# A change to a kernel

A Trainium2 kernel in raw Bass. Each change is traced through the code before it is run; then its result is given, and at the end why.

## The inputs

From the reference program:

~~~python
kernel_name = 'mk_seq_postln_d1_jaxref_r8_8279a6'
~~~

The reference program's inputs, by name, type and shape:

~~~text
L0_attn_hidden_states: float32 [8, 512, 256]
L0_attn_Wq: float32 [256, 256]
L0_attn_Wk: float32 [256, 256]
L0_attn_Wv: float32 [256, 256]
L0_attn_Wo: float32 [256, 256]
L0_attn_Wg1: float32 [8, 256]
L0_attn_Wg2: float32 [256, 8]
L0_attn_o_norm_weight: float32 [8]
L0_ffn_shared_w1: float32 [2, 256, 176]
L0_ffn_shared_b1: float32 [2, 176]
L0_ffn_shared_w2: float32 [2, 176, 256]
L0_ffn_shared_b2: float32 [2, 256]
L0_ffn_routed_w1: float32 [16, 256, 176]
L0_ffn_routed_b1: float32 [16, 176]
L0_ffn_routed_w2: float32 [16, 176, 256]
L0_ffn_routed_b2: float32 [16, 256]
L0_ffn_centroids: float32 [16, 256]
L0_ffn_bias: float32 [16]
~~~

## The kernel

This version passes the check below. Parts that the changes do not touch are left out, as marked.

~~~python
from contextlib import ExitStack
import concourse.bass as bass
from concourse import mybir
from concourse.alu_op_type import AluOpType as ALU
ACT = mybir.ActivationFunctionType
AX = mybir.AxisListType
F32 = mybir.dt.float32
F16 = mybir.dt.float16
BF16 = mybir.dt.bfloat16
I32 = mybir.dt.int32
P = 128
B, S, D = 8, 512, 256
H, HD = 32, 8
CHUNK, TOPK = 32, 4
NCH = S // CHUNK
NT = S // P
KT = D // P
CPT = P // CHUNK
KORDER = (0, 1, 3, 2)
HG = 4
NG = H // HG
SLOTS = 4
HW = 64
CR = SLOTS * HD
QW = D + D + D + HD
NE, NS, DF, KR = 16, 2, 176, 4
FS, FR = NS * DF, NE * DF
NSH = 3
CHUNKS = [(0, P), (P, P), (2 * P, FS - 2 * P)] + [(FS + P * i, P) for i in range(FR // P)]
NC = len(CHUNKS)
SCALE = HD ** -0.5
BIG = 1e30
PAD = -3e38
CHOSEN = 3e38
TOPW = NCH + 5
UNIT = 2.0 ** 15
OFF = 2.0 ** 15
ROOT = 0x5F3759DF
MOFF = {3: 0, 2: 512, 0: 896, 1: 1024}
POFF = {0: 0, 1: 512, 3: 896, 2: 1024}
SW = 1280
NU = 5
TU = NG * NU
RING = 2
PAIRS = ((0, 1, 0, 1, 0), (2, 1, 0, 2, 1), (0, 1, 2, 0, 1), (2, 0, 1, 2, 1))
BACK = ((2, 2, 2, 2, 2), (3, 3, 3, 3, 3), (3, 2, 4, 3, 3), (3, 3, 3, 3, 2))
C_FIRST, C_TOPK, C_MAX, C_BIAS = (0, 3), (3, 11), (11, 23), (23, 25)
MAX_STEPS = 2
MU = TU // MAX_STEPS
MC = (C_MAX[1] - C_MAX[0]) // MAX_STEPS
DEALT = [(c, part) for c in range(MC) for part in range(8)]
def dealt(u):
    return DEALT[u * len(DEALT) // MU:(u + 1) * len(DEALT) // MU]
C_ID, C_COS, C_SIN, C_AVG, C_BM, C_GM, C_SM, C_ONW, C_RB, C_B1 = 0, 128, 144, 160, 164, 180, 244, 308, 309, 325
C_W = C_B1 + NC
H_ID, H_IND, H_W = 0, 128, 192
G_ID, G_CQ, G_W = 0, 128, 256
ROW_G1 = 64
GP = 2 * NE + NS
def build(nc, xT_d, x_d, wa_d, wg2_d, wo_d, w1_d, w2_d, cent_d, b2_d, cf_d, ch_d, cg_d, one_d, out_d):
    with ExitStack() as ctx:
        def sb(name, shape, dt=F32):
            return ctx.enter_context(nc.sbuf_tensor(name, shape, dt))
        def sem(name):
            return ctx.enter_context(nc.semaphore(name))
        W1 = sb("W1", [P, 2, KT, FS + FR], F16)
        W2 = sb("W2", [P, 2, NC, D], F16)
        WA = sb("WA", [P, KT, QW])
        WO = sb("WO", [P, KT, D])
        CENT = sb("CENT", [P, 2, KT, NE], F16)
        ROWS = sb("ROWS", [P, FR], F16)
        WG2 = ROWS[ROW_G1:ROW_G1 + HD, 0:2 * D].bitcast(F32)
        onehot = ROWS[0:GP, :]
        CF = sb("CF", [P, C_W])
        CH = sb("CH", [P, H_W], F16)
        CG = sb("CG", [P, G_W], BF16)
        xT = sb("xT", [P, KT, S])
        UK = sb("UK", [P, 6144])
        UQ = sb("UQ", [P, HG * SW])
        EK = UK[:, 0:4096].bitcast(F16).rearrange("p (t h w) -> p t h w", t=NT, h=H)
        rot = UK[:, 4096:6144].rearrange("p (t c) -> p t c", t=NT)
        EQ = UQ[:, 0:4096].bitcast(F16).rearrange("p (t h w) -> p t h w", t=NT, h=H)
        PT = (UK[:, 0:HG * SW].rearrange("p (h w) -> p h w", h=HG),
              UQ[:, :].rearrange("p (h w) -> p h w", h=HG))
        ropeb = sb("ropeb", [P, 2 * D])
        KB = ropeb[:, :].rearrange("p (k d) -> p k d", k=KT)
# ... lines 87 to 99 left out
        CM = sb("CM", [P, H, SW // CHUNK])
# ... lines 101 to 112 left out
        CENTF = er[:, 0:KT, :]
# ... lines 114 to 120 left out
        GR = sb("GR", [P, S])
# ... lines 122 to 127 left out
        PS = ctx.enter_context(nc.psum_tensor("PS", [P, 8, 512], F32))
        PSH = PS[:, :, :].bitcast(F16)
        BK_H, BK_G, BK_Y = 4, 5, 6
        BK_PV, BK_OT = 4, 5
# ... lines 132 to 203 left out
        s_high = sem("s_high")
# ... lines 205 to 208 left out
        def settled_wait(eng, which, count):
            if not isinstance(count, int):
                count = eng.to_reg(count)
                eng.wait_ge(s_one, 1)
            eng.wait_ge(which, count)
        block = ctx.enter_context(nc.Block())
        NCONST = 10
# ... lines 216 to 232 left out
            def load_xT(b):
                sp.dma_start(xT[:, :, :], xT_d[bass.ds(b, 1)].rearrange("o (k p) s -> p (o k) s", p=P)).then_inc(s_xT, 16)
            def load_x(b):
                settled_wait(sp, pool_v, (b + 1) * NG + 1)
                sp.dma_start(x[:, :, :], x_d[bass.ds(b, 1)].rearrange("o (t p) d -> p (o t) d", p=P)).then_inc(s_x, 16)
            def store(b):
                settled_wait(sp, dve_out, (b + 1) * NT)
                sp.dma_start(out_d[bass.ds(b, 1)].rearrange("o (t p) d -> p (o t) d", p=P), x1n[:, :, :]).then_inc(s_out, 16)
# ... lines 241 to 253 left out
        def _(pe):
# ... lines 255 to 259 left out
            def project_v(b, j):
                if j == 0:
                    pe.wait_ge(s_xT, 16 * b + 16)
                for k in range(KT):
                    pe.matmul(PS[:, BK_Y + j // 2, (j % 2) * D:(j % 2 + 1) * D], xT[:, k, j * P:(j + 1) * P],
                              WA[:, k, 2 * D:3 * D], start=(k == 0), stop=(k == KT - 1))
            def project_qk(b, j):
                for k in range(KT):
                    mm = pe.matmul(PS[:, j, :], xT[:, k, j * P:(j + 1) * P], WA[:, k, 0:2 * D],
                                   start=(k == 0), stop=(k == KT - 1))
                mm.then_inc(pe_proj, 1)
            def project(b, first, last):
                for j in range(first, last):
                    project_v(b, j)
                    project_qk(b, j)
            def rank_rows(b):
                pe.wait_ge(act_v, 2 * b + 2)
                for k in range(KT):
                    mm = pe.matmul(PS[ROW_G1:ROW_G1 + HD, BK_Y, :], WA[:, k, 3 * D:QW], xT[:, k, :], start=(k == 0),
                                   stop=(k == KT - 1), tile_position=(0, ROW_G1))
                mm.then_inc(pe_g1, 1)
            def transpose_q(b, first, last):
                for m in range(KT):
                    for j in range(first, last):
                        mm = pe.transpose(PS[:, m, j * P:(j + 1) * P], rot[:, j, m * P:(m + 1) * P], ident)
                    if last == NT:
                        mm.then_inc(pe_qT, 1)
            def chunk_means(b, first, last):
                for j in range(first, last):
                    for m in range(KT):
                        mm = pe.matmul(PS[:, BK_Y + 1, D + m * NCH + j * CPT:D + m * NCH + (j + 1) * CPT],
                                       rot[:, j, D + m * P:D + (m + 1) * P], avg, start=True, stop=True)
                if last == NT:
                    mm.then_inc(pe_km, 1)
            def chunk_gates(b):
                pe.wait_ge(act_qT, (b + 1) * KT)
                pe.wait_ge(dve_kb, (b + 1) * KT)
                for j, bank in ((1, 3), (2, 0), (3, 1)):
                    for m in range(KT):
                        mm = pe.matmul(PS[:, bank, m * D:(m + 1) * D], qT[:, m, j * P:(j + 1) * P], KB[:, m, :],
                                       start=True, stop=True)
                    mm.then_inc(pe_gate, 1)
            def stack(E, bank, g, done):
                for j in range(NT):
                    for pr in range(2):
                        mm = pe.transpose(PSH[:, bank, pr * S + j * P:pr * S + (j + 1) * P],
                                          E[:, j, bass.ds(g * HG + 2 * pr, 2), :].rearrange("p h w -> p (h w)"), identh)
                mm.then_inc(done, 1)
# ... lines 308 to 326 left out
            def x1_transpose(m):
                pe.wait_ge(dve_ln, (m + 1) * NT)
                for k in range(KT):
                    for j in range(NT):
                        mm = pe.transpose(PS[:, 4 + k, j * P:(j + 1) * P], x1n[:, j, k * P:(k + 1) * P], ident)
                    mm.then_inc(pe_x1T, 1)
            def router(m):
                pe.wait_ge(dve_z, 2 * m + 1)
                pe.wait_ge(act_x1T, (m + 1) * KT)
                pe.wait_ge(dve_x1T, (m + 1) * KT)
                pe.wait_ge(act_g1, min(m + 2, B) if isinstance(m, int) else m + 2)
                for j in range(NT):
                    for n, (k, a, c) in enumerate((k, a, c) for k in range(KT) for a, c in ((0, 0), (0, 1), (1, 0))):
                        mm = pe.matmul(PS[:, BK_Y, j * NE:(j + 1) * NE], x1T[:, a, k, j * P:(j + 1) * P], CENT[:, c, k, :],
                                       start=(n == 0), stop=(n == 3 * KT - 1))
                mm.then_inc(pe_rt, 1)
            def gate_rows(m):
                settled_wait(pe, dve_g, m + 1)
                for j in range(NT):
                    mm = pe.transpose(PSH[0:GP, BK_Y + 1, j * P:(j + 1) * P], gsp[:, j, :], identh)
                mm.then_inc(pe_gT, 1)
            def open_outputs(m):
                pe.wait_ge(act_gT, m + 1)
                for j in range(NT):
                    for e in range(2):
                        pe.matmul(PS[:, BK_Y + j // 2, (j % 2) * D:(j % 2 + 1) * D], gTp[:, j * P:(j + 1) * P], B2[:, e, :],
                                  start=(j % 2 == 0 and e == 0), stop=False, skip_group_check=True)
            def hidden_cols(c):
                return CHUNKS[c] if isinstance(c, int) else (FS + (c - NSH) * P, P)
            def up(m, c, part):
                f0, w = hidden_cols(c)
                if part == 0:
                    pe.wait_ge(act_h, m * NC + c + 1)
                for n in (2 * part, 2 * part + 1):
                    k, (a, e) = n // 3, ((0, 0), (0, 1), (1, 0))[n % 3]
                    mm = pe.matmul(PS[0:w, BK_H, :], W1[:, a, k, bass.ds(f0, w)], x1T[:, e, k, :],
                                   start=(n == 0), stop=(n == 5))
                if part == 2 and isinstance(c, int) and c < NSH:
                    mm.then_inc(pe_h, 1)
            def gate_of(m, c):
                pe.wait_ge(dve_h, m * (NC - NSH) + c - NSH + 1)
                pe.matmul(PS[:, BK_G, :], onehot[:, bass.ds((c - NSH) * P, P)], gTp, start=True, stop=True).then_inc(pe_h, 1)
            def down(m, c, j):
# ... lines 370 to 373 left out
                for a, e in ((0, 0), (0, 1), (1, 0)):
                    last = isinstance(c, int) and c == NC - 1 and (a, e) == (1, 0)
                    slot = c % 2 if isinstance(c, int) else None
                    mm = pe.matmul(PS[:, BK_Y + j // 2, (j % 2) * D:(j % 2 + 1) * D],
# ... lines 378 to 381 left out
            def turn(b, m, more):
# ... lines 383 to 390 left out
                pe.wait_ge(dve_rope, (b + 1) * NT)
                chunk_means(b, 2, NT)
                transpose_q(b, 2, NT)
                if m is not None:
                    up(m, 0, 1)
                    up(m, 0, 2)
                chunk_gates(b)
                if m is not None:
                    gate_rows(m)
                    for part in range(3):
                        up(m, 1, part)
                    open_outputs(m)
                    for j in range(NT):
                        down(m, 0, j)
                    for part in range(3):
                        up(m, 2, part)
                    for j in range(NT):
                        down(m, 1, j)
                if m is None:
                    pe.wait_ge(act_w, 6)
                    pe.wait_ge(dve_w, 7)
                pe.wait_ge(act_g1, b + 1)
                settled_wait(pe, dve_gm, b * 3 + 1)
                with pe.Fori(0, NG // 2) as i:
                    for u in range(2):
                        n = b * NG + i * 2 + u
                        if m is not None:
                            c = Routed(i * 2 + C_TOPK[0] + u, u + C_TOPK[0])
                            for part in range(3):
                                up_r(m, c, part)
                            gate_of(m, c.value)
                        if u == 0:
                            pe.wait_ge(pool_e, (b + 1) * NT + 1)
                        pe.wait_ge(act_kz, 2 * n + 1)
                        stack(EK, 2, i * 2 + u, pe_ek)
                        pe.wait_ge(act_eq, n + 1)
                        stack(EQ, 3, i * 2 + u, pe_eq)
                        if m is not None:
                            for j in range(NT):
                                down_r(m, c.before(), j)
                if m is None:
                    pe.wait_ge(s_init, 3)
                settled_wait(pe, dve_gm, (b + 1) * 3)
                with pe.Fori(0, MAX_STEPS) as i:
                    for u in range(MU):
                        if u == 1:
                            pe.wait_ge(act_kz, (b + 1) * 2 * NG + 1)
                            pe.wait_ge(act_eq, (b + 1) * NG + 1)
                        pe.wait_ge(dve_cm, b * TU + i * MU + u + 1)
                        score_unit(i * (NG // MAX_STEPS) + u // NU, u % RING, u % NU, False)
                        for cc, part in dealt(u) if m is not None else ():
                            c = Routed(i * MC + C_MAX[0] + cc, cc + C_MAX[0])
                            if part < 3:
                                up_r(m, c, part)
                            elif part == 3:
                                gate_of(m, c.value)
                            else:
                                down_r(m, c.before(), part - 4)
                if m is not None:
                    for part in range(3):
                        up(m, NC - 2, part)
                pe.wait_ge(dve_cm, (b + 1) * TU + RING)
                for j in range(NT):
                    mm = pe.matmul(PS[:, j // 2, (j % 2) * D:(j % 2 + 1) * D], g1T[:, j * P:(j + 1) * P], WG2,
                                   start=True, stop=True, tile_position=(ROW_G1, 0))
                    if j % 2:
                        mm.then_inc(pe_g, 1)
                def restack(j):
                    settled_wait(pe, dve_bias, b * NT + j + 1)
                    if j >= 2:
                        pe.wait_ge(act_eq2, b * 2 * NT + 2 * (j - 1))
                    elif j == 1:
                        pe.wait_ge(act_eg, 2 * b + 2)
                    for n in range(2):
                        for pr in range(8):
                            mm = pe.transpose(PSH[:, (2, 0)[j % 2] + n, pr * P:(pr + 1) * P],
                                              EQ[:, j, 16 * n + 2 * pr:16 * n + 2 * pr + 2, :].rearrange("p h w -> p (h w)"), identh)
                        mm.then_inc(pe_eq2, 1)
                def late_down(c):
                    for j in range(NT):
                        down(m, c, j)
                if m is not None:
                    gate_of(m, NC - 2)
                restack(0)
                if m is not None:
                    late_down(NC - 3)
                    for part in range(3):
                        up(m, NC - 1, part)
                restack(1)
                if m is not None:
                    gate_of(m, NC - 1)
                restack(2)
                restack(3)
                if m is not None:
                    late_down(NC - 2)
                settled_wait(pe, act_eq2, (b + 1) * 2 * NT)
                def unit(g, gs, d):
                    pe.wait_ge(act_p, b * TU + g * NU + d + 1 + RING - BACK[gs][d])
                    if gs == 1 and d == 0 and m is not None:
                        pe.wait_ge(dve_z, 2 * m + 3)
                    score_unit(g, PAIRS[gs][d], d, True)
                def outputs(g, gs, n):
                    t = KORDER[n]
                    pe.wait_ge(pool_p, (b * NG + g) * NT + n + 1)
                    if n == 0:
                        pe.wait_ge(pool_v, b * NG + g + 1 + 1)
                        pe.wait_ge(dve_o, b * NG + g + 1)
                    o, w = POFF[t], S - P * t
                    for hh in range(HG):
                        mm = pe.matmul(PS[32 * hh:32 * hh + HD + 1, BK_PV, t * P:S], vst[:, gs % 2, t, hh, :], PT[gs % 2][:, hh, o:o + w],
                                       start=(n == 0), stop=(n == NT - 1), skip_group_check=True, tile_position=(0, 32 * hh))
                    if n == NT - 1:
                        mm.then_inc(pe_pv, 1)
                def to_tokens(g):
                    n = b * NG + g
                    pe.wait_ge(dve_o, n + 1 + 1)
                    pe.wait_ge(dve_otok, n + 1)
                    for j in range(NT):
                        mm = pe.transpose(PS[:, BK_OT, j * P:(j + 1) * P], osb[:, j * P:(j + 1) * P], ident)
                    mm.then_inc(pe_oT, 1)
                def group(g, gs):
                    for d in range(3):
                        unit(g, gs, d)
                    if gs > 1:
                        to_tokens(g - 2)
                    for t in range(NT):
                        outputs(g - 1, gs - 1, t)
                        if t + 3 < NU:
                            unit(g, gs, t + 3)
                for d in range(NU):
                    unit(0, 0, d)
                    if d == 1 and m is not None:
                        late_down(NC - 1)
                group(1, 1)
                with pe.Fori(0, NG // 2 - 1) as i:
                    for u in range(2):
                        group(i * 2 + 2 + u, 2 + u)
                if more:
                    pe.wait_ge(act_p, (b + 1) * TU + RING - 1)
                    project_v(b + 1, 0)
                to_tokens(NG - 2)
                for t in range(NT):
                    outputs(NG - 1, NG - 1, t)
                if more:
                    pe.wait_ge(act_p, (b + 1) * TU + RING)
                    project_qk(b + 1, 0)
                to_tokens(NG - 1)
                if more:
                    project(b + 1, 1, NT - 1)
                pe.wait_ge(dve_on, (b + 1) * (NG // 2))
                for k in range(KT):
                    for j in range(NT):
                        mm = pe.transpose(PS[:, 4 + k, j * P:(j + 1) * P], eg[:, j, k * P:(k + 1) * P], ident)
                    mm.then_inc(pe_aT, 1)
                pe.wait_ge(act_aT, (b + 1) * KT)
                for j in range(NT):
                    for k in range(KT):
                        mm = pe.matmul(PS[:, 4 + j // 2, (j % 2) * D:(j % 2 + 1) * D], aT[:, k, j * P:(j + 1) * P],
                                       WO[:, k, :], start=(k == 0), stop=(k == KT - 1))
                    if j % 2:
                        mm.then_inc(pe_att, 1)
                if more:
                    project(b + 1, NT - 1, NT)
            class Routed:
                def __init__(self, value, static):
                    self.value, self.slot = value, static % 2
                def before(self):
                    r = Routed(self.value - 1, 0)
                    r.slot = 1 - self.slot
                    return r
            def up_r(m, c, part):
                up(m, c.value, part)
            def down_r(m, c, j):
                if j == 0:
                    pe.wait_ge(pool_hp, m * NC + c.value + 3)
                for a, e in ((0, 0), (0, 1), (1, 0)):
                    mm = pe.matmul(PS[:, BK_Y + j // 2, (j % 2) * D:(j % 2 + 1) * D], hp[:, c.slot, a, j * P:(j + 1) * P],
                                   W2[:, e, bass.ds(c.value, 1), :].rearrange("p o n -> p (o n)"), start=False, stop=False,
                                   skip_group_check=True)
                if j == NT - 1:
                    mm.then_inc(pe_y, 1)
            project(0, 0, NT)
            turn(0, None, True)
            with pe.Fori(1, B - 1) as b:
                turn(b, b - 1, True)
            turn(B - 1, B - 2, False)
            m = B - 1
            x1_transpose(m)
            router(m)
            for c in (0, 1):
                for part in range(3):
                    up(m, c, part)
            gate_rows(m)
            open_outputs(m)
            for c in range(2, NC + 2):
                if c < NC:
                    for part in range(3):
                        up(m, c, part)
                    if c >= NSH:
                        gate_of(m, c)
                for j in range(NT):
                    down(m, c - 2, j)
        @block.scalar
        def _(act):
            for credit in (act_kz, act_eq, act_h):
                act.sem_inc(credit, 1)
            act.wait_ge(s_const, 16 * (NCONST - 1))
            nc.scalar.activation(hr[:, 1, 0:1], CF[:, 0:1], ACT.Exp).then_inc(act_p, RING)
            for n in range(2):
                act.wait_ge(s_w[n], 16)
                nc.scalar.activation(W1[:, 0, n, :], (UK, UQ)[n][:, 0:FS + FR], ACT.Copy).then_inc(act_w, 1)
            def high_w2(n):
                c0, c1 = ((0, 13), (13, NC))[n]
                act.wait_ge(s_w[n + 2], 16)
                src = qf if n == 0 else kz[0][:, :, :].rearrange("p a s -> p (a s)").bitcast(F32)
                nc.scalar.activation(W2[:, 0, c0:c1, :].rearrange("p c n -> p (c n)"), src[:, 0:(c1 - c0) * D],
                                     ACT.Copy).then_inc(act_w, 1)
            def relu(m, c, slot):
                w = CHUNKS[c][1] if isinstance(c, int) else P
                act.wait_ge(pe_h, m * NC + c + 1)
                act.wait_ge(pool_hp, m * NC + c + 1)
                bias = b1[0:w, c:c + 1] if isinstance(c, int) else b1[:, bass.ds(c, 1)]
                nc.scalar.activation(hr[0:w, slot, :], PS[0:w, BK_H, :], ACT.Relu, bias=bias).then_inc(act_h, 1)
            def high(m, c, slot):
                w = CHUNKS[c][1] if isinstance(c, int) else P
                if isinstance(c, int) and c < NSH:
                    act.wait_ge(act_h, m * NC + c + 2)
                else:
                    act.wait_ge(dve_h, m * (NC - NSH) + c - NSH + 2)
                act.wait_ge(pe_y, m * NC + c + 1)
                nc.scalar.activation(hp[0:w, slot, 0, :], hr[0:w, slot, :], ACT.Copy).then_inc(s_high, 1)
            def chunks(m, first, last):
                for c in range(first, last):
                    relu(m, c, c % 2)
                    high(m, c, c % 2)
            def x1T_parts(m):
                for k in range(KT):
                    act.wait_ge(pe_x1T, m * KT + k + 1)
                    if k == 0:
                        act.wait_ge(pe_y, m * NC + 2)
                    nc.scalar.activation(x1T[:, 0, k, :], PS[:, 4 + k, :], ACT.Copy).then_inc(act_x1T, 1)
            def route(m):
                act.wait_ge(pe_rt, m + 1)
                nc.scalar.activation(er[:, :, :].rearrange("p t e -> p (t e)"), PS[:, BK_Y, 0:NT * NE], ACT.Exp,
                                     scale=-1.0).then_inc(act_rt, 1)
            def gate_rows(m):
                act.wait_ge(pe_gT, m + 1)
                nc.scalar.activation(gTp, PSH[0:GP, BK_Y + 1, 0:S], ACT.Copy).then_inc(act_gT, 1)
            def stack_high(b, first, last):
                for j in range(first, last):
                    act.wait_ge(dve_rope, b * NT + j + 1)
                    if j == 0:
                        act.wait_ge(pe_pv, b * NG + 2)
                    for E, c0, s0, step in ((EQ, 0, 0, 1), (EK, D, 0, 2)):
                        src = rot[:, j, c0:c0 + D].rearrange("p (h d) -> p h d", h=H).unsqueeze(2).to_broadcast([P, H, 2, HD])
                        dst = E[:, j, :, 0:CR].rearrange("p h (s d) -> p h s d", s=SLOTS)[:, :, s0:s0 + step + 1:step, :]
                        nc.scalar.activation(dst, src, ACT.Copy).then_inc(act_e, 1)
            def copy_v(b):
                for i in range(2):
                    act.wait_ge(pe_proj, b * NT + 2 * i + 2)
                    if i == 0:
                        act.wait_ge(dve_x1, 2 * b + 1)
                    nc.scalar.activation(v[:, 2 * i:2 * i + 2, :].rearrange("p t d -> p (t d)"), PS[:, BK_Y + i, :],
                                         ACT.Copy).then_inc(act_v, 1)
            def turn(b, m, more):
                act.wait_ge(pe_g1, b + 1)
                nc.scalar.activation(g1T, PS[ROW_G1:ROW_G1 + HD, BK_Y, :], ACT.Copy).then_inc(act_g1, 1)
                if m is not None:
                    x1T_parts(m)
                stack_high(b, 2, 3)
                if m is not None:
                    route(m)
                for k in range(KT):
                    act.wait_ge(pe_qT, b * KT + k + 1)
                    nc.scalar.activation(qT[:, k, :], PS[:, k, :], ACT.Copy).then_inc(act_qT, 1)
                stack_high(b, 3, NT)
                if m is not None:
                    chunks(m, 0, 1)
                if m is not None:
                    gate_rows(m)
                    chunks(m, 1, C_FIRST[1])
                with act.Fori(0, NG // 2) as i:
                    for u in range(2):
                        n = b * NG + i * 2 + u
                        if m is not None:
                            c = i * 2 + C_TOPK[0] + u
                            relu(m, c, (C_TOPK[0] + u) % 2)
                        act.wait_ge(pe_ek, n + 1)
                        for h in range(2):
                            nc.scalar.activation(kz[h][64 * h:64 * h + 64, bass.ds(i * 4 + u * 2, 2), :],
                                                 PSH[64 * h:64 * h + 64, 2, :].rearrange("p (a s) -> p a s", a=2),
                                                 ACT.Copy).then_inc(act_kz, 1)
                        act.wait_ge(pe_eq, n + 1)
                        nc.scalar.activation(qET[:, bass.ds(i * 4 + u * 2, 2), :],
                                             PSH[:, 3, :].rearrange("p (a s) -> p a s", a=2), ACT.Copy).then_inc(act_eq, 1)
                if m is not None:
                    with act.Fori(0, MAX_STEPS) as i:
                        for u in range(MC):
                            c = i * MC + C_MAX[0] + u
                            relu(m, c, (C_MAX[0] + u) % 2)
                            high(m, c, (C_MAX[0] + u) % 2)
                for i in range(2):
                    act.wait_ge(pe_g, 2 * b + i + 1)
                    nc.scalar.activation(eg[:, 2 * i:2 * i + 2, :].rearrange("p t d -> p (t d)"), PS[:, i, :], ACT.Exp,
                                         scale=-1.0).then_inc(act_eg, 1)
                act.wait_ge(pe_mx, (b + 1) * TU + 1)
                for j in range(NT):
                    if m is not None and j == 0:
                        relu(m, NC - 2, NC % 2)
                    for n in range(2):
                        act.wait_ge(pe_eq2, (b * NT + j) * 2 + n + 1)
                        nc.scalar.activation(qET[:, 8 * n:8 * n + 8, j * P:(j + 1) * P],
                                             PSH[:, (2, 0)[j % 2] + n, :].rearrange("p (a s) -> p a s", a=8),
                                             ACT.Copy).then_inc(act_eq2, 1)
                    if m is not None and j == 1:
                        relu(m, NC - 1, (NC - 1) % 2)
                        high(m, NC - 2, NC % 2)
                if m is not None:
                    high(m, NC - 1, (NC - 1) % 2)
                def probabilities(g, gs):
                    for d in range(NU):
                        act.wait_ge(pe_sc, b * TU + g * NU + d + 1)
                        if d == 0:
                            act.wait_ge(pe_pv, b * NG + g + 1)
                        bank = (0, 2, BK_Y)[PAIRS[gs][d]]
                        src = PS[:, bank:bank + 2, :].rearrange("p a c -> p (a c)")
                        if d < HG:
                            dst = PT[gs % 2][:, d, 0:1024]
                        else:
                            dst = PT[gs % 2][:, :, 1024:SW]
                            src = src.rearrange("p (h c) -> p h c", h=HG)
                        nc.scalar.activation(dst, src, ACT.Exp, scale=SCALE).then_inc(act_p, 1)
                probabilities(0, 0)
                probabilities(1, 1)
                with act.Fori(0, NG // 2 - 1) as i:
                    for u in range(2):
                        probabilities(i * 2 + 2 + u, 2 + u)
                for k in range(KT):
                    act.wait_ge(pe_aT, b * KT + k + 1)
                    nc.scalar.activation(aT[:, k, :], PS[:, 4 + k, :], ACT.Copy).then_inc(act_aT, 1)
                if more:
                    stack_high(b + 1, 0, 2)
                    copy_v(b + 1)
            copy_v(0)
            high_w2(0)
            act.wait_ge(dve_w, 2)
            stack_high(0, 0, 2)
            high_w2(1)
            nc.scalar.activation(CENT[:, 0], CENTF[:, :, :], ACT.Copy).then_inc(act_w, 1)
            nc.scalar.activation(B2[:, 0, :], B2F, ACT.Copy).then_inc(act_w, 1)
            turn(0, None, True)
            with act.Fori(1, B - 1) as b:
                turn(b, b - 1, True)
            turn(B - 1, B - 2, False)
            m = B - 1
            x1T_parts(m)
            route(m)
            chunks(m, 0, 2)
            gate_rows(m)
            chunks(m, 2, NSH)
            for c in range(NSH, NC):
                relu(m, c, c % 2)
        @block.gpsimd
        def _(pool):
            for credit in (pool_v, pool_e):
                pool.sem_inc(credit, 1)
            pool.sem_inc(pool_hp, 2)
            zero = pool.to_reg(0.0)
            whole = lambda t: t[:, :, :].rearrange("p a s -> p (a s)").bitcast(F32)
            nc.gpsimd.memset(whole(kz[1]), 0.0).then_inc(s_one, 1)
            nc.gpsimd.memset(hp[:, :, :, :], 0.0)
            nc.gpsimd.memset(vst[:, :, :, :, HD:HD + 1], 1.0).then_inc(s_init, 1)
            pool.drain()
            pool.wait_ge(dve_w, 2)
            def low(m, c, slot):
                w = CHUNKS[c][1] if isinstance(c, int) else P
                pool.wait_ge(s_high, m * NC + c + 1)
                nc.gpsimd.tensor_tensor(hp[0:w, slot, 1, :], hr[0:w, slot, :], hp[0:w, slot, 0, :],
                                        ALU.subtract).then_inc(pool_hp, 1)
            def turn(b, m):
                settled_wait(pool, pe_pv, b * NG + 2)
                nc.gpsimd.memset(EQ[:, :, :, CR:HW].bitcast(F32), 0.0)
                nc.gpsimd.memset(EK[:, :, :, CR + NCH:HW].bitcast(F32), 0.0)
                for j in range(NT):
                    nc.gpsimd.tensor_scalar(EK[:, j, :, CR:CR + NCH], ind[:, j:j + 1, :].to_broadcast([P, H, NCH]),
                                            1.0, 0.0, ALU.mult, ALU.add)
                    for n, (E, c0, hi, lo, step) in enumerate(((EQ, 0, 0, 2, 1), (EK, D, 0, 1, 2))):
                        pool.wait_ge(act_e, (b * NT + j) * 2 + n + 1)
                        src = rot[:, j, c0:c0 + D].rearrange("p (h d) -> p h d", h=H).unsqueeze(2).to_broadcast([P, H, 2, HD])
                        e4 = E[:, j, :, 0:CR].rearrange("p h (s d) -> p h s d", s=SLOTS)
                        ins = nc.gpsimd.tensor_tensor(e4[:, :, lo:lo + step + 1:step, :], src,
                                                      e4[:, :, hi:hi + step + 1:step, :], ALU.subtract)
                    ins.then_inc(pool_e, 1)
                if m is None:
                    pool.drain()
                    pool.wait_ge(dve_w, 4)
                    nc.gpsimd.memset(whole(kz[0])[HW:P], 0.0).then_inc(s_init, 1)
                    pool.drain()
                if m is not None:
                    for c in range(*C_FIRST):
                        low(m, c, c % 2)
                    for (first, last), steps in ((C_TOPK, NG // 2), (C_MAX, MAX_STEPS)):
                        n = (last - first) // steps
                        pool.drain()
                        with pool.Fori(0, steps) as i:
                            for u in range(n):
                                low(m, i * n + first + u, (first + u) % 2)
                    for c in range(*C_BIAS):
                        low(m, c, c % 2)
                def stage(g, gs):
                    settled_wait(pool, pe_pv, b * NG + g + 1)
                    vg = v[:, :, bass.ds(g * HG * HD, HG * HD)].rearrange("p t (h d) -> p t h d", h=HG)
                    ones = vst[:, gs % 2, :, :, HD:HD + 1].to_broadcast([P, NT, HG, HD])
                    nc.gpsimd.tensor_tensor(vst[:, gs % 2, :, :, 0:HD], vg, ones, ALU.mult).then_inc(pool_v, 1)
                def causal(g, gs):
                    for n, t in enumerate(KORDER):
                        if n in (0, 3):
                            settled_wait(pool, act_p, b * TU + g * NU + (HG if n == 0 else NU) + RING)
                        block = PT[gs % 2][:, :, POFF[t]:POFF[t] + P]
                        nc.gpsimd.affine_select(block, block, [[0, HG], [1, P]], ALU.is_ge, zero, base=0,
                                                channel_multiplier=-1).then_inc(pool_p, 1)
# ... lines 812 to 827 left out
        def _(dve):
# ... lines 829 to 840 left out
            def low_w2(n):
                c0, c1 = ((0, 13), (13, NC))[n]
                dve.wait_ge(act_w, n + 3)
                src = qf if n == 0 else kz[0][:, :, :].rearrange("p a s -> p (a s)").bitcast(F32)
                nc.vector.tensor_tensor(W2[:, 1, c0:c1, :].rearrange("p c n -> p (c n)"), src[:, 0:(c1 - c0) * D],
                                        W2[:, 0, c0:c1, :].rearrange("p c n -> p (c n)"), ALU.subtract).then_inc(dve_w, 1)
            def link(ins):
                dve.drain()
                return ins
            def gated(m, c, slot, split=False):
                dve.wait_ge(pe_h, m * NC + c + 1)
                dve.wait_ge(act_h, m * NC + c + 2)
                nc.vector.tensor_tensor(hr[:, slot, :], hr[:, slot, :], PS[:, BK_G, :], ALU.mult).then_inc(dve_h, 1)
                if split:
                    dve.drain()
                    dve.wait_ge(pe_y, m * NC + c + 1)
                    nc.vector.tensor_copy(hp[:, slot, 0, :], hr[:, slot, :]).then_inc(s_high, 1)
            def root_guess(n):
                a, y, t = ms[:, 0:n], ry[:, 0:n], rt[:, 0:n]
                link(nc.vector.tensor_scalar(t.bitcast(I32), a.bitcast(I32), 1, None, ALU.logical_shift_right))
                link(nc.vector.tensor_scalar(y.bitcast(I32), t.bitcast(I32), -1.0, float(ROOT), ALU.mult, ALU.add))
            def newton(n, steps):
                a, y, t = ms[:, 0:n], ry[:, 0:n], rt[:, 0:n]
                for _ in range(steps):
                    link(nc.vector.tensor_tensor(t, y, y, ALU.mult))
                    link(nc.vector.scalar_tensor_tensor(out=t, in0=t, scalar=-0.5, in1=a, op0=ALU.mult, op1=ALU.mult))
                    link(nc.vector.scalar_tensor_tensor(out=y, in0=t, scalar=1.5, in1=y, op0=ALU.add, op1=ALU.mult))
# ... lines 868 to 880 left out
            def x1T_parts(m):
                for k in range(KT):
                    dve.wait_ge(act_x1T, m * KT + k + 1)
                    nc.vector.tensor_tensor(x1T[:, 1, k, :], PS[:, 4 + k, :], x1T[:, 0, k, :], ALU.subtract).then_inc(dve_x1T, 1)
# ... lines 885 to 906 left out
            def finish(m):
                dve.wait_ge(pe_y, (m + 1) * NC + 2)
                for i in range(2):
                    xs = x1n[:, 2 * i:2 * i + 2, :].rearrange("p t d -> p (t d)")
                    nc.vector.scalar_tensor_tensor(out=xs, in0=xs, scalar=2.0, in1=PS[:, BK_Y + i, :],
                                                   op0=ALU.mult, op1=ALU.add).then_inc(dve_z, 1)
                dve.drain()
                layernorm(x1n, x1n, dve_out)
                dve.drain()
# ... lines 916 to 923 left out
                    nc.vector.tensor_tensor(w, t, sj, ALU.mult)
                    link(nc.vector.tensor_tensor(o, t, cj, ALU.mult))
                    nc.vector.tensor_tensor(o[:, :, 0, :], o[:, :, 0, :], w[:, :, 1, :], ALU.subtract)
                    nc.vector.tensor_tensor(o[:, :, 1, :], o[:, :, 1, :], w[:, :, 0, :], ALU.add).then_inc(dve_rope, 1)
                    dve.drain()
            def block_diagonal(b):
                dve.wait_ge(pe_km, b + 1 + 1)
                for k in range(KT):
                    nc.vector.tensor_tensor(
                        KB[:, k, :].rearrange("p (h n) -> p h n", n=NCH),
                        PS[:, BK_Y + 1, D + k * NCH:D + (k + 1) * NCH].unsqueeze(1).to_broadcast([P, 16, NCH]),
                        bmask.unsqueeze(2).to_broadcast([P, 16, NCH]), ALU.mult).then_inc(dve_kb, 1)
            def best(b, j, bank):
                dve.wait_ge(pe_gate, b * 3 + j + 1)
                nc.vector.tensor_tensor(gmask[:, :, 0:NCH], PS[:, bank, :].rearrange("p (h n) -> p h n", n=NCH),
                                        gm_c[:, j:j + 1, :].to_broadcast([P, H, NCH]), ALU.add).then_inc(dve_gm, 1)
                dve.drain()
                for h in range(H):
                    nc.vector.max(top8[:, h, :], gmask[:, h, 0:NCH])
                dve.drain()
            def mark(half):
                if half == 0:
                    link(nc.vector.memset(top8[:, :, TOPK - 1:8], PAD))
                for h in range(half * H // 2, (half + 1) * H // 2):
                    nc.vector.match_replace(rep[:, h, :], top8[:, h, :], gmask[:, h, :], CHOSEN)
            def select(j):
                dve.drain()
                link(nc.vector.tensor_scalar(rep[:, :, 0:NCH], rep[:, :, 0:NCH], BIG, OFF, ALU.is_gt, ALU.mult))
                link(nc.vector.tensor_tensor(rep[:, :, 0:NCH], rep[:, :, 0:NCH],
                                             sm_c[:, j:j + 1, :].to_broadcast([P, H, NCH]), ALU.add))
                link(nc.vector.tensor_scalar(cbias[:, j], rep[:, :, 0:NCH], -OFF, None, ALU.max))
            def turn(b, m, more):
                rope(b, 2, 3)
                if m is not None:
                    x1T_parts(m)
                rope(b, 3, NT)
                if m is not None:
                    route(m, b)
                else:
                    low_w2(0)
                    block_diagonal(b)
                    low_w2(1)
                    dve.wait_ge(act_w, 6)
                    nc.vector.tensor_tensor(CENT[:, 1], CENTF[:, :, :], CENT[:, 0], ALU.subtract).then_inc(dve_w, 1)
                    nc.vector.tensor_tensor(B2[:, 1, :], B2F, B2[:, 0, :], ALU.subtract).then_inc(dve_w, 1)
                    nc.vector.tensor_scalar(WO[:, :, :], WO[:, :, :], onw, None, ALU.mult).then_inc(dve_w, 1)
                gates = iter(range(*C_TOPK) if m is not None else ())
                def gate_next():
                    for c in gates:
                        gated(m, c, c % 2, split=True)
                        break
                best(b, 1, 3)
                mark(0)
                mark(1)
                select(1)
                gate_next()
                for j, bank in ((2, 0), (3, 1)):
                    best(b, j, bank)
                    gate_next()
                    mark(0)
                    mark(1)
                    gate_next()
                    select(j)
                    gate_next()
                for _ in range(*C_TOPK):
                    gate_next()
                settled_wait(dve, pe_gate, (b + 1) * 3 + 1)
                with dve.Fori(0, MAX_STEPS) as i:
                    for u in range(MU):
                        dve.wait_ge(pe_mx, b * TU + i * MU + u + 1 + 1)
                        h0, d = (i * (NG // MAX_STEPS) + u // NU) * HG, u % NU
                        src = PS[:, 2 * (u % RING):2 * (u % RING) + 2, :].rearrange("p a (c k) -> p (a c) k", k=CHUNK)
                        if d < HG:
                            dst = CM[:, bass.ds(h0 + d, 1), 0:32].rearrange("p o c -> p (o c)")
                        else:
                            dst = CM[:, bass.ds(h0, HG), 32:40]
                            src = src.rearrange("p (h c) k -> p h c k", h=HG)
                        nc.vector.tensor_reduce(dst, src, AX.X, ALU.max).then_inc(dve_cm, 1)
                        for cc, part in dealt(u - 1) if m is not None and u else ():
                            if part == 3:
                                gated(m, i * MC + C_MAX[0] + cc, (C_MAX[0] + cc) % 2)
                dve.drain()
                for j in range(NT):
                    w = CPT * (j + 1)
                    link(nc.vector.scalar_tensor_tensor(out=rep[:, :, 0:w], in0=cbias[:, j, :, 0:w], scalar=UNIT,
                                                        in1=CM[:, :, MOFF[j] // CHUNK:MOFF[j] // CHUNK + w],
                                                        op0=ALU.mult, op1=ALU.add))
                    link(nc.vector.tensor_reduce(negm[:, :], rep[:, :, 0:w], AX.X, ALU.max, negate=True))
                    link(nc.vector.tensor_scalar(negm[:, :], negm[:, :], 1.0 / UNIT, None, ALU.mult))
                    if j == 0:
                        dve.wait_ge(pe_eq, (b + 1) * NG)
                    nc.vector.tensor_tensor(EQ[:, j, :, CR:CR + NCH], cbias[:, j],
                                            negm[:, :].unsqueeze(2).to_broadcast([P, H, NCH]), ALU.add).then_inc(dve_bias, 1)
                    dve.drain()
                    if m is not None and j >= 2:
                        gated(m, C_BIAS[0] + j - 2, (C_BIAS[0] + j - 2) % 2)
                settled_wait(dve, act_eg, (b + 1) * 2)
                e2 = eg.rearrange("p t d -> p (t d)")
                link(nc.vector.tensor_scalar(e2, e2, 1.0, None, ALU.add))
                link(nc.vector.reciprocal(e2, e2))
                if m is not None:
                    finish(m)
                def copy_outputs(g):
                    dve.wait_ge(pe_pv, b * NG + g + 1 + 2)
                    nc.vector.tensor_copy(osb[:, :], PS[:, BK_PV, :]).then_inc(dve_o, 1)
                def keep(g, u):
                    dve.wait_ge(pe_oT, b * NG + g + 1 + 1)
                    nc.vector.tensor_copy(otok[:, :, u * HG:(u + 1) * HG, :],
                                          PS[:, BK_OT, :].rearrange("p (t h d) -> p t h d", t=NT, h=HG)[:, :, :, 0:HD + 1]
                                          ).then_inc(dve_otok, 1)
                def two_groups(i, last):
                    w = 2 * HG * HD
                    eg_i = eg[:, :, bass.ds(i * w, w)]
                    keep(i * 2, 0)
                    copy_outputs(i * 2 + 1)
                    keep(i * 2 + 1, 1)
                    dve.drain()
                    u8, s1 = otok[:, :, :, 0:HD], otok[:, :, :, HD]
                    tok = lambda t: t[:, 0:NT * 2 * HG].rearrange("p (t h) -> p t h", t=NT)
                    nc.vector.tensor_tensor(sq, u8, u8, ALU.mult)
                    link(nc.vector.tensor_tensor(tok(rt), s1, s1, ALU.mult))
                    link(nc.vector.tensor_reduce(tok(ms), sq, AX.X, ALU.add))
                    link(nc.vector.scalar_tensor_tensor(out=tok(ms), in0=tok(rt), scalar=HD * 1e-6, in1=tok(ms),
                                                        op0=ALU.mult, op1=ALU.add))
                    link(nc.vector.tensor_scalar(tok(ms), tok(ms), 1.0 / HD, None, ALU.mult))
                    root_guess(NT * 2 * HG)
                    newton(NT * 2 * HG, 1)
                    if not last:
                        copy_outputs(i * 2 + 2)
                    newton(NT * 2 * HG, 2)
                    link(nc.vector.tensor_tensor(sq, u8, tok(ry).unsqueeze(3).to_broadcast([P, NT, 2 * HG, HD]), ALU.mult))
                    eg_4 = eg_i.rearrange("p t (h d) -> p t h d", d=HD)
                    link(nc.vector.tensor_tensor(eg_4, sq, eg_4, ALU.mult).then_inc(dve_on, 1))
                copy_outputs(0)
                with dve.Fori(0, NG // 2 - 1) as i:
                    two_groups(i, False)
                two_groups(NG // 2 - 1, True)
                if more:
                    rope(b + 1, 0, 2)
                if m is not None:
                    settled_wait(dve, s_out, 16 * m + 32)
                dve.wait_ge(s_x, 16 * b + 16)
                for i in range(2):
                    dve.wait_ge(pe_att, 2 * b + i + 1)
                    nc.vector.tensor_tensor(x1n[:, 2 * i:2 * i + 2, :].rearrange("p t d -> p (t d)"), PS[:, 4 + i, :],
                                            x[:, 2 * i:2 * i + 2, :].rearrange("p t d -> p (t d)"), ALU.add).then_inc(dve_x1, 1)
                dve.drain()
                layernorm(x1n, x1n, dve_ln)
            rope(0, 0, 2)
            for n in range(2):
                dve.wait_ge(act_w, n + 1)
                nc.vector.tensor_tensor(W1[:, 1, n, :], (UK, UQ)[n][:, 0:FS + FR], W1[:, 0, n, :], ALU.subtract).then_inc(dve_w, 1)
            turn(0, None, True)
            with dve.Fori(1, B - 1) as b:
                turn(b, b - 1, True)
            turn(B - 1, B - 2, False)
            m = B - 1
            x1T_parts(m)
            route(m)
            for c in range(NSH, NC):
                gated(m, c, c % 2, split=True)
            finish(m)
def kernel(**inputs):
    import numpy as np
    import ml_dtypes
    import concourse.bacc as bacc
    from concourse.bass_utils import run_bass_kernel_spmd as run
    a = {k[3:]: np.asarray(val) for k, val in inputs.items()}
    f32 = np.float32
    x = np.ascontiguousarray(a["attn_hidden_states"])
    cf = np.zeros((P, C_W), f32)
    p = np.arange(P)
    cf[:, C_ID:C_ID + P] = np.eye(P, dtype=f32)
    inv_freq = f32(1.0) / np.power(f32(10000.0), np.arange(0, HD, 2, dtype=f32) / f32(HD))
    freqs = np.arange(S, dtype=f32)[:, None] * inv_freq[None, :].astype(f32)
    tab = lambda t: t.astype(f32).reshape(NT, P, HD // 2).transpose(1, 0, 2).reshape(P, -1)
    cf[:, C_COS:C_COS + 16] = tab(np.cos(freqs))
    cf[:, C_SIN:C_SIN + 16] = tab(np.sin(freqs))
    cf[:, C_AVG:C_AVG + CPT] = (p[:, None] // CHUNK == np.arange(CPT)) / f32(CHUNK)
    cf[:, C_BM:C_BM + 16] = p[:, None] // HD == np.arange(16)
    own = (np.arange(NT)[None, :, None] * CPT + p[:, None, None] // CHUNK)
    n = np.arange(NCH)[None, None, :]
    cf[:, C_GM:C_GM + 64] = np.where(n < own, 0.0, -BIG).reshape(P, -1)
    cf[:, C_SM:C_SM + 64] = np.where(n == own, 0.0, -OFF).reshape(P, -1)
    ch = np.zeros((P, H_W), np.float16)
    ch[:, H_ID:H_ID + P] = np.eye(P)
    ch[:, H_IND:H_IND + 64] = np.where(n == own, UNIT, 0.0).reshape(P, -1)
    cg = np.zeros((P, G_W), f32)
    cg[:, G_ID:G_ID + P] = np.eye(P)
    cg[:, G_CQ:G_CQ + P] = np.where(p[None, :] > p[:, None], -BIG, 0.0)
    one = np.zeros((GP, FR), np.float16)
    one[0:2 * NE] = np.tile((np.arange(FR) // DF)[None, :] == np.arange(NE)[:, None], (2, 1))
    cf[:, C_ONW] = np.tile(a["attn_o_norm_weight"], P // HD)
# ... lines 1117 to 1141 left out
    args = [nc.dram_tensor(key, val.shape, mybir.dt.from_np(val.dtype), kind="ExternalInput").ap()
            for key, val in arrays.items()]
    args.append(nc.dram_tensor("out", (B, S, D), F32, kind="ExternalOutput").ap())
# ... lines 1145 to 1147 left out
~~~

## The check

Each version is built for the chip and then run in the instruction-level simulator with its race detector on. The run must end, and the outputs must be finite and agree with the reference within bounds. A version can fail by a data race, a semaphore race, a deadlock, NaN or inf, wrong values, a read of memory that it has not written, or a refusal by the build. The simulator fills memory that was never written with NaN and refuses most reads of bytes that still belong to an earlier tile.

## Change 1, to the kernel above

~~~diff
--- before.py
+++ after.py
@@ -483,6 +483,7 @@
                 restack(3)
                 if m is not None:
                     late_down(NC - 2)
+                    late_down(NC - 1)
                 settled_wait(pe, act_eq2, (b + 1) * 2 * NT)
                 def unit(g, gs, d):
                     pe.wait_ge(act_p, b * TU + g * NU + d + 1 + RING - BACK[gs][d])
@@ -519,8 +520,6 @@
                             unit(g, gs, t + 3)
                 for d in range(NU):
                     unit(0, 0, d)
-                    if d == 1 and m is not None:
-                        late_down(NC - 1)
                 group(1, 1)
                 with pe.Fori(0, NG // 2 - 1) as i:
                     for u in range(2):
@@ -697,6 +696,8 @@
                 for j in range(NT):
                     if m is not None and j == 0:
                         relu(m, NC - 2, NC % 2)
+                    if m is not None and j == 3:
+                        high(m, NC - 1, (NC - 1) % 2)
                     for n in range(2):
                         act.wait_ge(pe_eq2, (b * NT + j) * 2 + n + 1)
                         nc.scalar.activation(qET[:, 8 * n:8 * n + 8, j * P:(j + 1) * P],
@@ -705,8 +706,6 @@
                     if m is not None and j == 1:
                         relu(m, NC - 1, (NC - 1) % 2)
                         high(m, NC - 2, NC % 2)
-                if m is not None:
-                    high(m, NC - 1, (NC - 1) % 2)
                 def probabilities(g, gs):
                     for d in range(NU):
                         act.wait_ge(pe_sc, b * TU + g * NU + d + 1)
~~~

### Trace

1. Hunks in order.
 - PE, after `restack(3)`: adds `late_down(NC - 1)`. It reads `hp` slot 0 and W2, accumulates in banks 6 and 7, and touches `pool_hp` and `pe_y`.
 - PE, unit loop: removes the same call after `unit(0, 0, 1)`.
 - ACT, `j` loop: adds `high(m, NC - 1, ...)` at the top of trip j=3. It reads `hr` slot 0, writes `hp` slot 0 high half, waits on `dve_h` and `pe_y`, and increments `s_high`.
 - ACT, after the loop: removes that `high`.

2. Constants. FS=352 and FR=2816, so NC=3+22=25. `C_BIAS` is chunks 23 and 24; both calls concern chunk 24, slot 0. `gate_of(m,3)` at m=0 waits for `dve_h` 1 before any gated work, so `dve_h` carries one credit. `finish` waits for `pe_y` (m+1)*25+2, which implies two credits. `act_h` has one and `pool_hp` two, both printed.

3. Can ACT pass the moved `high`? It waits for `dve_h` 22m+23, meaning all 22 gated multiplies, chunk 24 included. That one runs on DVE after bias j=3 and needs `pe_h` 25m+25 (gate_of(24)) and `act_h` 25m+26 (relu(24)). PE issues gate_of(24) after `restack(1)`, once `dve_h` reaches 22m+22, meaning gated(23), at DVE trip j=2. Relu(24) sits in ACT trip j=1, ahead of the moved `high`. The DVE bias trips wait on no `act_eq2`. No producer needs an ACT copy of j=3.

4. Its other wait is `pe_y` 25m+25: two credits plus 23 downs, so down(22) is the last needed. PE issues `late_down(NC - 3)` between `restack(0)` and `restack(1)`; it needs low(22), whose high ran in the C_MAX loop. The wait is reachable, and it also protects `hp` slot 0 from being overwritten while down(22) reads it.

5. Does holding back the j=3 copies block PE? `restack(3)` waits for `dve_bias` 4b+4 and `act_eq2` 8b+4, the latter met by copies j=0 and j=1. `restack(2)` needs 8b+2, met by j=0. Neither needs ACT beyond `high`. In the j=1 trip, relu(24) needs gate_of(24), which PE issues before `restack(2)`; this is unchanged.

6. PE at the new place: down(23) needs low(23), from high(23) in ACT trip j=1. Down(24) then needs low(24), which Pool runs directly after low(23), on `s_high` 25m+25. The lines of `down` holding its wait are partly left out; `down_r` shows the form 25m+c+3, here 25m+27, reached by two credits and 25 lows. ACT issues high(24) before its j=3 copies, so that holds. With `high` left behind the copies it would also be reachable, because the copies need only `restack(3)`, issued earlier.

7. Could a middle turn, b=3 and m=2, differ? High(24) waits for `dve_h` 67 and `pe_y` 75; down(22) brings `pe_y` to 2+50+23=75. In the last overlapped turn, b=7 and m=6, `pe_y` 175 equals 2+150+23. Turn 0 has m None and skips both calls. The final tail for m=7 is untouched.

8. Is data order lost on `hr` or `hp`? `high` reads `hr` after the `dve_h` increment attached to gated(24). Low(22), the former reader of the slot, is behind relu(24)'s `pool_hp` wait of 25m+25. Low(24) follows the `s_high` increment attached to high(24). `s_high` increments from DVE belong to the top-k chunks; the bias chunks' come from ACT in unchanged order 23, 24.

9. PSUM: down(24) accumulates in banks 6 and 7. Unit group 0 uses pairs 0 and 1, banks 0 to 3, so its former neighbours did not share them. `restack(3)` writes banks 0 and 1. The first score use of banks 6 and 7 is `unit(1, 1, 0)` with PAIRS entry 2, behind `dve_z` 2m+3. `finish` reads the banks after `pe_y` (m+1)*25+2, which counts down(24). Down order remains 22, 23, 24, so the closing stop is still last.

10. Waits leaving the old place: PE had passed `act_eq2` 8(b+1) and two `act_p` waits before down(24). Those guard `qET` and banks 0 to 3, none of which it touches. The score units still follow `settled_wait(pe, act_eq2, ...)`. ACT `probabilities` still follows both copies and `high`; its first write to UK waits for `pe_sc`.

11. Banks 4 and 5: the first PV write to bank 4 follows in group 1, after relu(24); the first `to_tokens` waits for `dve_o`, whose DVE copy follows gated(24) and its read of bank 5. The move changes none of that.

12. The riskiest new access is down(24) reading `hp` slot 0 early, closed by the `pool_hp` wait behind low(24) and `s_high`. The riskiest new wait is `dve_h` inside ACT trip j=3, closed by `gated` following `dve_bias` without needing that trip. The forecast is a pass, with modest doubt over the hidden part of `down`.

Verdict before the run: it passes the check (chance of passing: 90 in 100).

### Result

The version passed the check.

## Why change 1 passed

A near version failed with a semaphore race:

~~~text
SemaphoreRace: DVE (I-9371) increments semaphore 161:s_high from 24 to 25 and is not ordered after Pool (I-7518)'s wait for it >= 24, which can be met by Activation (I-6620) (incremented it to 24) and also by this update: on hardware the wait may pass after either.
~~~

From that version to this one:

~~~diff
--- before.py
+++ after.py
@@ -697,4 +697,6 @@
                     if m is not None and j == 0:
                         relu(m, NC - 2, NC % 2)
+                    if m is not None and j == 3:
+                        high(m, NC - 1, (NC - 1) % 2)
                     for n in range(2):
                         act.wait_ge(pe_eq2, (b * NT + j) * 2 + n + 1)
@@ -1014,5 +1016,5 @@
                     dve.drain()
                     if m is not None and j >= 2:
-                        gated(m, C_BIAS[0] + j - 2, (C_BIAS[0] + j - 2) % 2, split=j == 3)
+                        gated(m, C_BIAS[0] + j - 2, (C_BIAS[0] + j - 2) % 2)
                 settled_wait(dve, act_eg, (b + 1) * 2)
                 e2 = eg.rearrange("p t d -> p (t d)")
~~~

The easiest place to break is who announces chunk 24's high half. Pool's `low(23)` waits for `s_high` at `m * NC + c + 1`, which is 24 at m=0. Here `high(m, NC - 2, NC % 2)` in ACT trip j=1 and the moved `high(m, NC - 1, (NC - 1) % 2)` in trip j=3 both increment from Activation. So 24 always comes from chunk 23.

The near version lacked the ACT line and used `split=j == 3`, so DVE's `tensor_copy` incremented `s_high` for chunk 24. Its message shows DVE going from 24 to 25, able to meet Pool's wait for 24 as well. `gated(24)` waits only for `pe_h` (gate_of(24)), `act_h` (relu(24), issued before `high(23)`) and `pe_y` (down(22)). None of them orders it after `high(23)` or Pool's wait. The message states the rule: a wait must not be meetable by either of two unordered increments.

DVE's other increments are safe by code. `gated(3)` waits for relu(3), behind ACT's `high(2)`. ACT's `high(11)` waits on `dve_h` from `gated(11)`, behind DVE's copy of chunk 10.

The earlier `late_down(NC - 1)` closes no cycle. `high(24)` needs `gated(24)` and down(22), and neither needs ACT's j=3 copies. Its banks 6 and 7 are next read by `finish`, behind `pe_y`, and next written behind `dve_z` 2m+3.

The trace in hindsight. The forecast was right. Step 8 decided the semaphore question by keeping chunks 23 and 24 on ACT; steps 3 to 6 decided progress. One statement in step 8 is false: "`s_high` increments from DVE belong to the top-k chunks". In the tail at m=7, `for c in range(NSH, NC)` with `split=True` makes DVE increment for chunks 3 to 24, 22 of them; only chunks 0 to 2 come from ACT there. The conclusion for the overlapped turns stands. Step 6 relied on left-out lines of `down` for its Pool wait, and step 9's closing stop is left out too. The pass settles that doubt for the simulator only; the chip is not run.

To carry over. When the increment for one item in a counted sequence moves or changes engine, check that it is ordered after the previous item's increment or after the wait for the previous count; if it is ordered after neither, that wait can be met by either.
